# A change to a kernel

A Trainium2 kernel in raw Bass for eight cores. Each change is traced through the code before it is run; then its result is given, and at the end why.

## The inputs

From the reference program:

~~~python
kernel_name = 'mk_seq_postln_d1_jaxref_2048_b321e4'
~~~

The reference program's inputs, by name, type and shape, before any split over the cores:

~~~text
L0_attn_hidden_states: float32 [8, 2048, 2048]
L0_attn_q_a_w: float32 [1536, 2048]
L0_attn_q_a_ln_w: float32 [1536]
L0_attn_q_b_w: float32 [3072, 1536]
L0_attn_kv_a_w: float32 [576, 2048]
L0_attn_kv_a_ln_w: float32 [512]
L0_attn_kv_b_w: float32 [4096, 512]
L0_attn_o_w: float32 [2048, 2048]
L0_ffn_gate_w: float32 [5632, 2048]
L0_ffn_up_w: float32 [5632, 2048]
L0_ffn_down_w: float32 [2048, 5632]
L0_ffn_gate_s: float32 [5632]
L0_ffn_up_s: float32 [5632]
L0_ffn_down_s: float32 [2048]
~~~

## The kernel

This version passes the check below. Parts that the changes do not touch are left out, as marked.

~~~python
import numpy as np
from contextlib import ExitStack
import concourse.bass as bass
import concourse.mybir as mybir
from concourse.bass_utils import run_bass_kernel_spmd
F32 = mybir.dt.float32
BF16 = mybir.dt.bfloat16
AX = mybir.AxisListType.X
AF = mybir.ActivationFunctionType
ALU = mybir.AluOpType
D = 2048
H = 16
NOPE, ROPE, VD = 128, 64, 128
QHD = NOPE + ROPE
QL = 1536
LAT = 512
KVA = LAT + ROPE
# ... lines 18 to 20 left out
DC = D // 128
QLC = QL // 128
LATC = LAT // 128
IC = INTER // 128
HALF = IC // 2
NEG = -1.0e30
def after(eng, sem, count):
    if count > 0:
        eng.wait_ge(sem, count)
def open_sems(nc, es, names):
    return [es.enter_context(nc.semaphore(n)) for n in names.split()]
def latent(nc, io, T, S):
    NP = S // 512
    NX = 7
    NR = 3
# ... lines 36 to 48 stand in the diff
        cRotT = sb("cRotT", [128, 128])
        rot32 = sb("rot32", [128, 128], F32)
        ones = sb("ones32", [128, 128], F32)
        rbc = sb("rbc", [128, S], F32)
        kcos = sb("kcos", [64, 512], F32)
        ksin = sb("ksin", [64, 512], F32)
# ... lines 55 to 58 left out
        rc = sb("rc", [128, 512], F32)
        P = [es.enter_context(nc.psum_tensor(f"pL{b}", [128, 512], F32)) for b in range(8)]
        pC, pK, pS, pQ = P[0:4], P[4], P[5], P[6:8]
        t1, t2 = sq, [accC, accQ]
        raw = [kraw[:].bitcast(BF16)[:, i * 512:(i + 1) * 512] for i in range(2)]
        w_in = open_sems(nc, es, " ".join(f"l_w{j}" for j in range(LATC + 1 + QLC)))
        x_in = open_sems(nc, es, " ".join(f"l_x{j}" for j in range(NX)))
        qb_in = open_sems(nc, es, " ".join(f"l_qb{j}" for j in range(NR)))
        (consts, casts, kc_in, init, xquad, c_mm, k_mm, q_mm, sumc_mm, rot_mm, sumq_mm, sqc, accc, sqq, accq, rqa_ok,
         msc, rootc, rc_ok, c_out, kraw_ok, kr1, kr2, kpe_ok, msq, rootq, rbc_ok, prod, q_out, raw_ok, qrot, r1, r2,
         r3) = open_sems(
# ... lines 70 to 76 left out
        with nc.Block(no_gpsimd_drain=True) as blk:
            @blk.gpsimd
            def _(gp):
# ... lines 80 to 108 left out
            def _(sp):
                sp.dma_start(out=qln[:], in_=io["qaln_cols"]).then_inc(consts, 16)
                sp.dma_start(out=kln[:], in_=io["kvln_cols"]).then_inc(consts, 16)
                sp.dma_start(out=rot32[:], in_=io["rotT"]).then_inc(consts, 16)
                for t in range(NP):
                    after(sp, kpe_ok, t)
                    sp.dma_start(out=kcos[:], in_=io["cos_fm2"][0:64, t * 512:(t + 1) * 512]).then_inc(kc_in, 16)
                    sp.dma_start(out=ksin[:], in_=io["sin_fm2"][0:64, t * 512:(t + 1) * 512]).then_inc(kc_in, 16)
            @blk.tensor
            def _(pe):
                def group(t, ps, w, width, done, last=False):
                    for d in range(DC):
# ... lines 121 to 123 left out
                        mm = pe.matmul(ps, w[:, d * width:(d + 1) * width], xq[n % NX][:, (d % 4) * 512:(d % 4 + 1) * 512],
# ... lines 125 to 166 left out
                for m, (n, ch, piece) in enumerate(items):
# ... lines 168 to 172 left out
                    for k in range(QLC):
                        mm = pe.matmul(pC[m % 4][:], qbw[n % NR][:, k * 128:(k + 1) * 128],
# ... lines 175 to 183 left out
            def _(act):
                act.wait_ge(consts, 48)
                for t in range(NP):
                    for j in range(LATC):
                        act.wait_ge(c_mm, LATC * t + j + 1)
                        if j == 0:
                            after(act, sumc_mm, t)
                            dst = accC
                        else:
                            dst = sq[j % 2]
# ... lines 194 to 201 left out
                    for j in range(QLC):
# ... lines 203 to 207 left out
                        if j == 0:
                            after(act, sumq_mm, t)
                            dst = accQ
                        else:
                            dst = sq[j % 2]
# ... lines 213 to 222 left out
                for m, (n, ch, piece) in enumerate(items):
                    if ch >= 16:
# ... lines 225 to 227 left out
                        act.activation(raw[r % 2], pC[m % 4][:], AF.Copy).then_inc(raw_ok, 1)
            @blk.vector
            def _(dve):
                dve.memset(ones[:], 1.0).then_inc(init, 1)
                dve.memset(kraw[64:128, :], 0.0).then_inc(init, 1)
                dve.memset(kpe_lo[64:128, :], 0.0).then_inc(init, 1)
                dve.wait_ge(consts, 48)
                def norm_q(t):
                    piece = rbc[:, t * 512:(t + 1) * 512]
                    dve.wait_ge(sumq_mm, t + 1)
                    dve.tensor_scalar(piece, pS[:], QHD / QL, EPS_RMS * QHD,
                                      op0=ALU.mult, op1=ALU.add).then_inc(msq, 1)
                    dve.wait_ge(rootq, t + 1)
                    dve.reciprocal(piece, piece).then_inc(rbc_ok, 1)
                for t in range(NP):
                    tok = slice(t * 512, (t + 1) * 512)
                    for j in range(LATC):
                        if t > 0 and j == 0:
                            norm_q(t - 1)
                        dve.wait_ge(sqc, LATC * t + j + 1)
                        if j > 0:
                            after(dve, accc, (LATC - 1) * t + j - 1)
# ... lines 250 to 252 left out
                    for j in range(QLC):
                        m = QLC * t + j
                        if j == 1:
                            dve.wait_ge(sumc_mm, t + 1)
                            after(dve, c_out, LATC * t)
                            dve.tensor_scalar(rc[:], pS[:], 1.0 / LAT, EPS_RMS,
                                              op0=ALU.mult, op1=ALU.add).then_inc(msc, 1)
                            dve.wait_ge(rootc, t + 1)
# ... lines 261 to 268 stand in the diff
                            dve.tensor_add(accQ[:], accQ[:], sq[j % 2][:]).then_inc(accq, 1)
                        if j == 3:
                            dve.wait_ge(rot_mm, t + 1)
                            dve.tensor_mul(kcos[:], pK[0:64, :], kcos[:]).then_inc(kr1, 1)
                            dve.tensor_mul(ksin[:], pS[0:64, :], ksin[:]).then_inc(kr2, 1)
                            dve.wait_ge(kr1, t + 1)
                            dve.wait_ge(kr2, t + 1)
                            dve.tensor_add(kpe_lo[0:64, tok], kcos[:], ksin[:]).then_inc(kpe_ok, 1)
                def finish_rope(m):
                    _, ch, piece = items[m]
                    r = pe_count(m)
                    tok = slice(piece * 512, (piece + 1) * 512)
                    dve.wait_ge(qrot, r + 1)
                    dve.tensor_mul(t2[r % 2][:], pK[:], sinf[:, tok]).then_inc(r2, 1)
# ... lines 283 to 289 stand in the diff
                    if m == 0:
                        norm_q(NP - 1)
# ... lines 292 to 298 stand in the diff
                        dve.tensor_mul(t1[pe_count(m) % 2][:], pC[m % 4][:], cosf[:, tok]).then_inc(q_out, 1)
                    if m > 0 and items[m - 1][1] >= 16:
                        dve.wait_ge(q_out, m)
                        finish_rope(m - 1)
                dve.wait_ge(q_out, len(items))
# ... lines 304 to 525 stand in the diff
        def sb(name, shape, dt=BF16):
            return es.enter_context(nc.sbuf_tensor(name, list(shape), dt))
        ow = sb("ow_bf", [128, DC * D])
        x2 = sb("x2", [128, D], F32)
        x1tm = [sb(f"x1tm{i}", [128, D]) for i in range(2)]
# ... lines 531 to 533 left out
        pOP = es.enter_context(nc.psum_tensor("pOP", [128, D], F32))
        pTR = es.enter_context(nc.psum_tensor("pTR4", [128, 512], F32))
        stage, stats, cI, OX = T["stage"], T["stats"], T["cI"], T["OX"]
        (st0, st1, cast, own0, own1, own_cast, x_in0, x_in1, prod, resid, sums, negmean, mean, square, var, recip,
         root, applied, xpose, xevict, x1_st0, x1_st1) = open_sems(
            nc, es, "a4_st0 a4_st1 a4_cast a4_own0 a4_own1 a4_own_cast a4_x_in0 a4_x_in1 a4_prod a4_resid a4_sums"
            " a4_negmean a4_mean a4_square a4_var a4_recip a4_root a4_applied a4_xpose a4_xevict a4_x1_st0 a4_x1_st1")
        x1_st = [x1_st0, x1_st1]
        landed, own_landed, x_in = [st0, st1], [own0, own1], [x_in0, x_in1]
        with nc.Block(no_gpsimd_drain=True) as blk:
            @blk.sync
            def _(sp):
                n = 0
                for d in range(0, DC, 2):
                    for c in range(0, D, 512):
                        after(sp, cast, n - 1)
                        sp.dma_start(out=stage[n % 2][:], in_=io["ow_l"][d][:, c:c + 512]).then_inc(landed[n % 2], 16)
                        n += 1
            @blk.gpsimd
            def _(gp):
                def store(t):
                    gp.wait_ge(applied, t + 1)
                    gp.dma_start(out=T["x1_rows"][t * 128:(t + 1) * 128, :],
                                 in_=x1tm[t % 2][:]).then_inc(x1_st[t % 2], 16)
                for t in range(TC):
                    after(gp, resid, t - 1)
                    gp.dma_start(out=xst[t % 2][:], in_=io["x"][t * 128:(t + 1) * 128, :]).then_inc(x_in[t % 2], 16)
                    if t > 0:
                        store(t - 1)
                store(TC - 1)
                for par in range(2):
                    gp.wait_ge(x1_st[par], 16 * (TC // 2))
            @blk.tensor
            def _(pe):
                def transposes(t):
                    pe.wait_ge(applied, t + 1)
                    for d4 in range(4):
                        after(pe, xevict, 4 * t + d4)
                        for dd in range(4):
                            c = (d4 * 4 + dd) * 128
                            mm = pe.matmul(pTR[:, dd * 128:(dd + 1) * 128], x1tm[t % 2][:, c:c + 128], cI[:],
                                           start=True, stop=True)
                        mm.then_inc(xpose, 1)
                for t in range(TC):
                    after(pe, resid, t)
                    for hv in range(DC):
# ... lines 580 to 584 left out
                        for j in range(4):
                            mm = pe.matmul(pOP[:, j * 512:(j + 1) * 512],
# ... lines 587 to 594 left out
            def _(act):
                m = 0
                for d in range(1, DC, 2):
                    for c in range(0, D, 1024):
                        after(act, own_cast, m - 1)
                        act.dma_start(out=own[m % 2][:], in_=io["ow_l"][d][:, c:c + 1024]).then_inc(own_landed[m % 2], 16)
                        act.wait_ge(own_landed[m % 2], 16 * (m // 2 + 1))
                        act.copy(ow[:, d * D + c:d * D + c + 1024], own[m % 2][:]).then_inc(own_cast, 1)
                        m += 1
                for t in range(TC):
                    act.wait_ge(negmean, t + 1)
                    act.wait_ge(resid, t + 1)
                    after(act, root, t)
                    act.activation(junk[:], x2[:], AF.Square, bias=stats[:, 11:12],
                                   accum_out=stats[:, 12:13]).then_inc(square, 1)
                    act.wait_ge(recip, t + 1)
                    act.activation(stats[:, 13:14], stats[:, 13:14], AF.Sqrt).then_inc(root, 1)
# ... lines 612 to 649 left out
def ffn(nc, io, T, S, out_hbm):
    NG = 2
    GT = S // NG
    TB = GT // 128
    HT = GT // 2
    DP = D // 512
    QT = IC // 4
    R = 6
    PG = 2 * IC + DP * QT
    with ExitStack() as es:
        def sb(name, shape, dt=BF16):
            return es.enter_context(nc.sbuf_tensor(name, list(shape), dt))
        h_fm = sb("h_fm", [128, IC * GT])
        ring = [sb(f"fw{i}", [128, D]) for i in range(R)]
# ... lines 664 to 672 left out
        P = [es.enter_context(nc.psum_tensor(f"pF{b}", [128, 512], F32)) for b in range(8)]
        OX = T["OX"]
# ... lines 675 to 690 left out
        with nc.Block(no_gpsimd_drain=True) as blk:
            @blk.gpsimd
            def _(gp):
                for n in range(NG * PG):
                    m = n - R
                    if m >= 0:
                        grp, i = m // PG, m % PG
                        if i < 2 * IC:
                            gp.wait_ge(gate_mm if i % 2 == 0 else up_mm, 2 * (grp * IC + i // 2) + 2)
                        else:
                            dp, q = (i - 2 * IC) // QT, (i - 2 * IC) % QT
                            if q == QT - 1:
                                gp.wait_ge(down_mm, TB * (grp * DP + dp + 1))
                            else:
                                gp.wait_ge(down_q, (grp * DP + dp) * (QT - 1) + q + 1)
                    i = n % PG
                    if i < 2 * IC:
                        src = io["gate_l"][i // 2] if i % 2 == 0 else io["up_l"][i // 2]
                    else:
                        src = io["down_q"][i - 2 * IC]
                    gp.dma_start(out=ring[n % R][:], in_=src).then_inc(slots[n % R], 16)
# ... lines 712 to 750 left out
            def _(pe):
                def take_tile(n):
                    pe.wait_ge(slots[n % R], 16 * (n // R + 1))
                for grp in range(NG):
# ... lines 755 to 771 left out
                    for dp in range(DP):
                        for q in range(QT):
                            n = grp * PG + 2 * IC + dp * QT + q
                            take_tile(n)
                            for hf in range(2):
                                for i4 in range(4):
                                    ii = 4 * q + i4
                                    for tc in range(4 * hf, 4 * hf + 4):
# ... lines 780 to 783 left out
                                        mm = pe.matmul(P[tc][:], h_fm[:, ii * GT + tc * 128:ii * GT + (tc + 1) * 128],
# ... lines 785 to 791 left out
            def _(act):
                act.wait_ge(scales, 48)
                for grp in range(NG):
                    for ii in range(IC):
                        for half in range(2):
                            m = 2 * (grp * IC + ii) + half
                            act.wait_ge(gate_mm, m + 1)
                            after(act, hdn, m - 1)
                            act.activation(sil[half][:], P[4 * (ii % 2) + half][:], AF.Silu,
                                           scale=gates[:, ii:ii + 1]).then_inc(silu, 1)
                    act.wait_ge(var_ok, grp + 1)
                    act.activation(rstd[:], rstd[:], AF.Sqrt).then_inc(root, 1)
                act.wait_ge(nmr_ok, NG)
                act.wait_ge(rstd_ok, NG)
                for tc in range(1, TB, 2):
                    row = OXf[:, tc * D:(tc + 1) * D]
                    act.activation(row, row, AF.Identity, bias=nmr[:, tc:tc + 1],
                                   scale=rstd[:, tc:tc + 1]).then_inc(row_act, 1)
                    act.wait_ge(row_act, tc // 2 + 1)
                    act.dma_start(out=out_hbm[GT + tc * 128:GT + (tc + 1) * 128, :], in_=row).then_inc(stored_act, 16)
                act.wait_ge(stored_act, 16 * (TB // 2))
            @blk.vector
            def _(dve):
                dve.wait_ge(scales, 48)
                for grp in range(NG):
# ... lines 817 to 831 left out
                    for dp in range(DP):
# ... lines 833 to 835 left out
                        for tc in range(TB):
                            dve.wait_ge(down_mm, e + tc + 1)
                            dve.tensor_tensor(piece(grp, dp, tc), P[tc][:], dsb[:, dp * 512:(dp + 1) * 512],
                                              ALU.mult).then_inc(evict, 1)
# ... lines 840 to 844 left out
                        for tc in range(TB):
                            dve.wait_ge(added, e + tc + 1)
                            s = (tc * DP + dp) * 6
                            dve.bn_stats(bst[:, s:s + 6], piece(grp, dp, tc)).then_inc(stat, 1)
                    dve.wait_ge(stat, TB * DP * (grp + 1))
# ... lines 850 to 855 left out
                    dve.tensor_scalar(rstd[:], var, 1.0, EPS_LN, op0=ALU.mult, op1=ALU.add).then_inc(var_ok, 1)
                    dve.wait_ge(root, grp + 1)
                    dve.reciprocal(rstd[:], rstd[:]).then_inc(rstd_ok, 1)
                    dve.wait_ge(rstd_ok, grp + 1)
                    dve.scalar_tensor_tensor(nmr[:], mean, -1.0, rstd[:], op0=ALU.mult,
                                             op1=ALU.mult).then_inc(nmr_ok, 1)
                for tc in range(0, TB, 2):
                    row = OXf[:, tc * D:(tc + 1) * D]
                    dve.tensor_scalar(row, row, mv[:, 2 * tc:2 * tc + 1], rstd[:, tc:tc + 1],
                                      op0=ALU.subtract, op1=ALU.mult).then_inc(row_ok, 1)
def build_program(S=2048):
    assert S % 512 == 0
    nc = bass.Bass("TRN2", target_bir_lowering=False)
# ... lines 869 to 875 stand in the diff
        "cos_fm2": [128, S], "sin_fm2": [128, S],
    }
    io = {k: nc.dram_tensor(k, s, F32, kind="ExternalInput").ap() for k, s in shapes.items()}
    out_hbm = nc.dram_tensor("out", [S, D], F32, kind="ExternalOutput").ap()
    with ExitStack() as es:
        def sb(stack, name, shape, dt=BF16, **kw):
            return stack.enter_context(nc.sbuf_tensor(name, list(shape), dt, **kw))
        T = {"x1_rows": nc.dram_tensor("x1_rows", [S, D], BF16).ap(),
             "x2_rows": nc.dram_tensor("x2_rows", [S // 2, D], F32).ap()}
        T["cI"] = sb(es, "cI", [128, 128])
        T["cMask"] = sb(es, "cMask", [128, 128])
# ... lines 887 to 907 stand in the diff
    qb = inputs["L0_attn_q_b_w"]
    kvb = inputs["L0_attn_kv_b_w"]
    gate_w = inputs["L0_ffn_gate_w"]
    up_w = inputs["L0_ffn_up_w"]
    down_w = inputs["L0_ffn_down_w"]
    o_w = inputs["L0_attn_o_w"]
    d = {}
    d["qa_t"] = ac(inputs["L0_attn_q_a_w"].reshape(QLC, 128, DC, 128).transpose(0, 3, 2, 1).reshape(QLC, 128, D))
    kva = inputs["L0_attn_kv_a_w"]
    d["kva_t"] = ac(kva[:LAT].reshape(LATC, 128, DC, 128).transpose(0, 3, 2, 1).reshape(LATC, 128, D))
    d["kpe_t"] = ac(kva[LAT:].reshape(ROPE, DC, 128).transpose(2, 1, 0).reshape(128, DC * ROPE))
    nope = [qb[h * QHD:h * QHD + NOPE] for h in range(H)]
    rope = [np.concatenate([qb[h * QHD + NOPE:(h + 1) * QHD] for h in (p, p + H // 2)], 0) for p in range(H // 2)]
    d["qb_t"] = ac(np.stack(nope + rope).reshape(24, 128, QLC, 128).transpose(0, 3, 2, 1).reshape(24, 128, QL))
    kk = np.stack([kvb[h * 256:h * 256 + 128] for h in range(H)], 0)
# ... lines 923 to 930 stand in the diff
    d["up_l"] = ac(up_w.reshape(IC, 128, DC, 128).transpose(0, 3, 2, 1)
                   .reshape(IC, 128, D))
    d["down_q"] = ac(down_w.T.reshape(IC // 4, 4, 128, 4, 512).transpose(3, 0, 2, 1, 4)
                     .reshape(IC, 128, D))
    d["qaln_cols"] = ac(inputs["L0_attn_q_a_ln_w"].reshape(QLC, 128).T)
    d["kvln_cols"] = ac(inputs["L0_attn_kv_a_ln_w"].reshape(LATC, 128).T)
    d["gates_c"] = ac(inputs["L0_ffn_gate_s"].reshape(IC, 128).T)
    d["ups_c"] = ac(inputs["L0_ffn_up_s"].reshape(IC, 128).T)
    d["downs_b"] = ac(np.broadcast_to(inputs["L0_ffn_down_s"][None, :], (128, D)))
# ... lines 940 to 963 left out
def kernel(**inputs):
    x = np.asarray(inputs["L0_attn_hidden_states"])
    B, S, _ = x.shape
# ... lines 967 to 978 left out
~~~

## The check

Each version is built for the chip and then run in the instruction-level simulator with its race detector on. The run must end, and the outputs must be finite and agree with the reference within bounds. A version can fail by a data race, a semaphore race, a deadlock, NaN or inf, wrong values, a read of memory that it has not written, or a refusal by the build. The simulator fills memory that was never written with NaN and refuses most reads of bytes that still belong to an earlier tile.

## Change 1, to the kernel above

~~~diff
--- before.py
+++ after.py
@@ -36,13 +36,14 @@
     with ExitStack() as es:
         def sb(name, shape, dt=BF16):
             return es.enter_context(nc.sbuf_tensor(name, list(shape), dt))
-        Q_all, rqa, c_fm, kpe_lo, cI, cMask = T["Q_all"], T["rqa_fm"], T["c_fm"], T["kpe_lo"], T["cI"], T["cMask"]
+        OX, Qp, c_fm, kpe_lo, cI, cMask = T["OX"], T["Qp"], T["c_fm"], T["kpe_lo"], T["cI"], T["cMask"]
+        rqa = sb("rqa_fm", [128, QLC * S])
         qln, kln = T["qln_c"], T["kln_c"]
-        qa_w = [Q_all[:, j * D:(j + 1) * D] for j in range(QLC)]
-        kv_w = [Q_all[:, (QLC + j) * D:(QLC + j + 1) * D] for j in range(LATC)]
-        pe_w = Q_all[:, (QLC + LATC) * D:(QLC + LATC) * D + DC * ROPE]
-        x0 = (QLC + LATC) * D + DC * ROPE
-        xq = [Q_all[:, x0 + i * 2048:x0 + (i + 1) * 2048] for i in range(NX)]
+        qa_w = [OX[:, j * D:(j + 1) * D] for j in range(QLC)]
+        kv_w = [OX[:, (QLC + j) * D:(QLC + j + 1) * D] for j in range(LATC)]
+        pe_w = Qp[:, 0:DC * ROPE]
+        x0 = DC * ROPE
+        xq = [Qp[:, x0 + i * 2048:x0 + (i + 1) * 2048] for i in range(NX)]
         qbw = [sb(f"qbw{i}", [128, QL]) for i in range(NR)]
         cosf = sb("cosf", [128, S])
         sinf = sb("sinf", [128, S])
@@ -261,8 +262,9 @@
                             dve.reciprocal(rc[:], rc[:]).then_inc(rc_ok, 1)
                             dve.wait_ge(rc_ok, t + 1)
                             for l in range(LATC):
-                                dve.tensor_mul(c_fm[:, l * S + t * 512:l * S + (t + 1) * 512], pC[l][:],
-                                               rc[:]).then_inc(c_out, 1)
+                                dve.scalar_tensor_tensor(c_fm[:, l * S + t * 512:l * S + (t + 1) * 512], pC[l][:],
+                                                         kln[:, l:l + 1], rc[:], op0=ALU.mult,
+                                                         op1=ALU.mult).then_inc(c_out, 1)
                         dve.wait_ge(sqq, m + 1)
                         if j > 0:
                             after(dve, accq, (QLC - 1) * t + j - 1)
@@ -283,7 +285,8 @@
                     dve.wait_ge(r2, r + 1)
                     dve.tensor_add(t2[r % 2][:], t2[r % 2][:], t1[r % 2][:]).then_inc(r3, 1)
                     dve.wait_ge(r3, r + 1)
-                    dve.tensor_mul(Q_all[:, ch * S + piece * 512:ch * S + (piece + 1) * 512], t2[r % 2][:], rbc[:, tok])
+                    dve.tensor_mul(Qp[:, (ch - 16) * S + piece * 512:(ch - 16) * S + (piece + 1) * 512], t2[r % 2][:],
+                                   rbc[:, tok])
                 dve.wait_ge(casts, 80)
                 for m, (n, ch, piece) in enumerate(items):
                     tok = slice(piece * 512, (piece + 1) * 512)
@@ -292,7 +295,7 @@
                         dve.wait_ge(rbc_ok, NP)
                     dve.wait_ge(prod, m + 1)
                     if ch < 16:
-                        dve.tensor_mul(Q_all[:, ch * S + piece * 512:ch * S + (piece + 1) * 512], pC[m % 4][:],
+                        dve.tensor_mul(OX[:, ch * S + piece * 512:ch * S + (piece + 1) * 512], pC[m % 4][:],
                                        rbc[:, tok]).then_inc(q_out, 1)
                     else:
                         dve.wait_ge(raw_ok, pe_count(m) + 1)
@@ -304,222 +307,264 @@
                 finish_rope(len(items) - 1)
 def attention(nc, io, T, S):
     TC, NP = S // 128, S // 512
+    NE, ND = 4, 4
+    ROWS = H * TC
     with ExitStack() as es:
         def sb(name, shape, dt=BF16):
             return es.enter_context(nc.sbuf_tensor(name, list(shape), dt))
         def ps(name, shape):
             return es.enter_context(nc.psum_tensor(name, list(shape), F32))
-        kfm = sb("kfm", [128, S])
-        vtm = sb("vtm", [128, S])
-        kvw = [sb(f"kvw3_{i}", [128, LAT]) for i in range(3)]
-        Ebuf = [sb(f"Ebuf{i}", [128, S]) for i in range(2)]
-        PTsb = [sb(f"PTsb{i}", [128, 512]) for i in range(2)]
-        Dg = [sb(f"Dg{i}", [128, 128]) for i in range(2)]
-        pPT = [ps("pPT0", [128, 512]), ps("pPT1", [128, 512])]
-        pS = ps("pS", [128, S])
-        pX = ps("pX", [128, 512])
-        pO = ps("pO", [128, 512])
-        ring = [(pS, r * 512) for r in range(NP)] + [(pX, 0)]
-        NR = len(ring)
-        stage, stats, cI, cMask, kln = T["stage"], T["stats"], T["cI"], T["cMask"], T["kln_c"]
-        c_fm, kpe, Q_all, OX = T["c_fm"], T["kpe_lo"], T["Q_all"], T["OX"]
-        (st0, st1, kvcast, kprod, k_out, vprod, v_out, score, mx, negmax, expd, rowsum, rsum, diag, ptr, pt_out,
-         pv, o_out, kpe_mv, kpe_hi) = open_sems(
-            nc, es, "a3_st0 a3_st1 a3_kvcast a3_kprod a3_k_out a3_vprod a3_v_out a3_score a3_mx a3_negmax"
-            " a3_expd a3_rowsum a3_rsum a3_diag a3_ptr a3_pt_out a3_pv a3_o_out a3_kpe_mv a3_kpe_hi")
-        landed = [st0, st1]
+        kfm = [sb(f"kfm{i}", [128, S]) for i in range(2)]
+        vt = [sb(f"vt{i}", [128, TC * 256]) for i in range(2)]
+        kw = [sb(f"kw{i}", [128, LAT]) for i in range(2)]
+        vw = [sb(f"vw{i}", [128, LATC * 256]) for i in range(2)]
+        E = [sb(f"E{i}", [128, S]) for i in range(NE)]
+        PT = [sb(f"PT{i}", [128, TC * 512]) for i in range(2)]
+        Dg = [sb(f"Dg{i}", [128, 128]) for i in range(ND)]
+        stat = sb("astat", [128, 4 * 8], F32)
+        pD = [ps(f"pD{i}", [128, 1024]) for i in range(3)]
+        pM = [ps(f"pM{i}", [128, 512]) for i in range(2)]
+        cI, cMask, c_fm, OX, Qp = T["cI"], T["cMask"], T["c_fm"], T["OX"], T["Qp"]
+        kpe = [T["kpe_lo"], sb("kpe_hi", [128, S])]
+        kw_in = open_sems(nc, es, "a_kw0 a_kw1")
+        vw_in = open_sems(nc, es, "a_vw0 a_vw1")
+        (score, mx, negmax, expd, summed, rsum, diag, turned, t_act, t_dve, kprod, k_out, vprod, v_out, pv, o_out,
+         khi_in, khi_zero) = open_sems(
+            nc, es, "a_score a_mx a_negmax a_expd a_summed a_rsum a_diag a_turned a_t_act a_t_dve a_kprod a_k_out"
+            " a_vprod a_v_out a_pv a_o_out a_khi_in a_khi_zero")
+        nseg = [1 if qc < 8 else 2 for qc in range(TC)]
+        segs = [sum(nseg[:qc]) for qc in range(TC + 1)]
         ngr = [qc // 4 + 1 for qc in range(TC)]
-        first = [sum(ngr[:qc]) for qc in range(TC + 1)]
-        G = first[TC]
+        grs = [sum(ngr[:qc]) for qc in range(TC + 1)]
+        odd = [sum(n // 2 for n in ngr[:qc]) for qc in range(TC + 1)]
+        def seg0(r):
+            return (r // TC) * segs[TC] + segs[r % TC]
+        def gr0(r):
+            return (r // TC) * grs[TC] + grs[r % TC]
+        def dve0(r):
+            return (r // TC) * odd[TC] + odd[r % TC]
+        def act0(r):
+            return gr0(r) - dve0(r)
+        def longs(r):
+            return (r // TC) * 8 + max(0, r % TC - 8)
         def width(qc, g):
-            return min(512, (qc + 1) * 128 - g * 512)
+            return min(1024, (qc + 1) * 128 - g * 1024)
+        def keys_at(s):
+            h, i = s // TC + 1, s % TC
+            return [(h, (i - 2) // 4)] if h < H and i % 4 == 2 else []
+        def values_at(s):
+            first = (0, 1, 3, 4, 5, 7, 8, 12)
+            p, i = s // (2 * TC) + 1, s % (2 * TC)
+            return ([(0, first.index(s))] if s in first else []) + (
+                [(p, (i - 9) // 2)] if p < H // 2 and i in range(9, 25, 2) else [])
+        def block_at(s):
+            n = (s - 6) // 4
+            return n if s % 4 == 2 and 0 <= n < H * NP else None
+        SLOTS = 4 * (H * NP - 1) + 7
+        bank_of, b = {}, 0
+        for j in range(NP):
+            bank_of["k", 0, j] = j % 2
+        for s in range(SLOTS):
+            r = s - 2
+            units = [(r, g) for g in range(ngr[r % TC])] if 0 <= r < ROWS else []
+            units += [("k", *u) for u in keys_at(s)] + [("v", *u) for u in values_at(s)]
+            for u in units:
+                b = 1 if block_at(s) is not None else 1 - b
+                bank_of[u] = b
         with nc.Block(no_gpsimd_drain=True) as blk:
-            @blk.sync
-            def _(sp):
-                for h in range(H):
-                    for j, src in enumerate((io["kvbk_l"][h], io["kvbv_l"][h])):
-                        n = 2 * h + j
-                        after(sp, kvcast, 4 * (n - 1))
-                        sp.dma_start(out=stage[n % 2][:], in_=src).then_inc(landed[n % 2], 16)
             @blk.gpsimd
             def _(gp):
-                gp.wait_ge(score, 8 * G)
-                gp.dma_start(out=kpe[64:128, :], in_=kpe[0:64, :]).then_inc(kpe_mv, 16)
+                gp.dma_start(out=kpe[1][64:128, :], in_=kpe[0][0:64, :]).then_inc(khi_in, 16)
+                for p in range(H // 2):
+                    for h in (2 * p, 2 * p + 1):
+                        after(gp, kprod, NP * (h - 1))
+                        gp.dma_start(out=kw[h % 2][:], in_=io["kvbk_l"][h]).then_inc(kw_in[h % 2], 16)
+                        if h % 2 == 0:
+                            after(gp, vprod, 8 * (p - 1))
+                            gp.dma_start(out=vw[p % 2][:], in_=io["kvbv_p"][p]).then_inc(vw_in[p % 2], 16)
+                gp.wait_ge(khi_in, 16)
             @blk.tensor
             def _(pe):
-                bank = [None, None]
+                freed = [None, None]
                 def take_bank(b):
-                    if bank[b] is not None:
-                        pe.wait_ge(bank[b][0], bank[b][1])
-                def keys(h):
-                    w = kvw[(2 * h) % 3]
-                    pe.wait_ge(kvcast, 8 * h + 4)
-                    for piece in range(NP):
-                        b = piece % 2
-                        take_bank(b)
+                    if freed[b] is not None:
+                        pe.wait_ge(*freed[b])
+                    return b
+                def keys(h, j):
+                    b = take_bank(bank_of["k", h, j])
+                    pe.wait_ge(kw_in[h % 2], 16 * (h // 2 + 1))
+                    for l in range(LATC):
+                        mm = pe.matmul(pM[b][:], kw[h % 2][:, l * 128:(l + 1) * 128],
+                                       c_fm[:, l * S + j * 512:l * S + (j + 1) * 512],
+                                       start=(l == 0), stop=(l == LATC - 1))
+                    mm.then_inc(kprod, 1)
+                    freed[b] = (k_out, h * NP + j + 1)
+                def values(p, j):
+                    b = take_bank(bank_of["v", p, j])
+                    pe.wait_ge(vw_in[p % 2], 16 * (p // 2 + 1))
+                    for t in (2 * j, 2 * j + 1):
                         for l in range(LATC):
-                            mm = pe.matmul(pPT[b][:], w[:, l * 128:(l + 1) * 128],
-                                           c_fm[:, l * S + piece * 512:l * S + (piece + 1) * 512],
+                            mm = pe.matmul(pM[b][:, (t % 2) * 256:(t % 2 + 1) * 256],
+                                           c_fm[:, l * S + t * 128:l * S + (t + 1) * 128],
+                                           vw[p % 2][:, l * 256:(l + 1) * 256],
                                            start=(l == 0), stop=(l == LATC - 1))
-                        mm.then_inc(kprod, 1)
-                        bank[b] = (k_out, h * NP + piece + 1)
-                def values(h):
-                    w = kvw[(2 * h + 1) % 3]
-                    pe.wait_ge(kvcast, 8 * h + 8)
-                    for t in range(TC):
-                        b = t % 2
-                        take_bank(b)
-                        for l in range(LATC):
-                            mm = pe.matmul(pPT[b][:, 0:128], c_fm[:, l * S + t * 128:l * S + (t + 1) * 128],
-                                           w[:, l * 128:(l + 1) * 128], start=(l == 0), stop=(l == LATC - 1))
-                        mm.then_inc(vprod, 1)
-                        bank[b] = (v_out, h * TC + t + 1)
-                def scores(h, qc):
-                    pch = 16 + h % 8
-                    if h == 8 and qc == 0:
-                        pe.wait_ge(kpe_hi, 1)
-                    for g in range(ngr[qc]):
-                        n, i = width(qc, g), h * G + first[qc] + g
-                        rt, off = ring[i % NR]
-                        pe.wait_ge(k_out, h * NP + g + 1)
-                        after(pe, expd, i - NR + 1)
-                        pe.matmul(rt[:, off:off + n], Q_all[:, h * S + qc * 128:h * S + (qc + 1) * 128],
-                                  kfm[:, g * 512:g * 512 + n], start=True, stop=False)
-                        if g == ngr[qc] - 1:
-                            m = off + (qc % 4) * 128
-                            pe.matmul(rt[:, m:m + 128], cI[:], cMask[:], start=False, stop=False)
-                        pe.matmul(rt[:, off:off + n], Q_all[:, pch * S + qc * 128:pch * S + (qc + 1) * 128],
-                                  kpe[:, g * 512:g * 512 + n], start=False, stop=True).then_inc(score, 1)
-                def weigh(h, qc):
-                    for b0 in range(ngr[qc]):
-                        i, sl = h * G + first[qc] + b0, b0 % 2
-                        kts = range(4 * b0, min(4 * b0 + 4, qc + 1))
-                        pe.wait_ge(diag, h * TC + qc + 1)
-                        take_bank(sl)
-                        for bb, kt in enumerate(kts):
-                            mm = pe.matmul(pPT[sl][:, bb * 128:(bb + 1) * 128],
-                                           Ebuf[qc % 2][:, kt * 128:(kt + 1) * 128], Dg[qc % 2][:],
-                                           start=True, stop=True)
-                        mm.then_inc(ptr, 1)
-                        bank[sl] = (pt_out, i + 1)
-                        if b0 > 0:
-                            apply(h, qc, b0 - 1)
-                    apply(h, qc, ngr[qc] - 1)
-                def apply(h, qc, b0):
-                    i, sl = h * G + first[qc] + b0, b0 % 2
-                    pe.wait_ge(pt_out, i + 1)
-                    if b0 == 0:
-                        pe.wait_ge(v_out, (h + 1) * TC)
-                        after(pe, o_out, h * TC + qc)
-                    kts = range(4 * b0, min(4 * b0 + 4, qc + 1))
-                    for bb, kt in enumerate(kts):
-                        mm = pe.matmul(pO[:, 0:128], vtm[:, kt * 128:(kt + 1) * 128],
-                                       PTsb[sl][:, bb * 128:(bb + 1) * 128],
-                                       start=(kt == 0), stop=(kt == qc))
-                    mm.then_inc(pv, 1)
-                keys(0)
-                values(0)
-                for h in range(H):
-                    for qc in range(TC + 2):
-                        if qc < TC:
-                            scores(h, qc)
-                        if qc >= 2:
-                            weigh(h, qc - 2)
-                        if qc == TC and h + 1 < H:
-                            keys(h + 1)
-                    if h + 1 < H:
-                        values(h + 1)
+                    mm.then_inc(vprod, 1)
+                    freed[b] = (v_out, p * 8 + j + 1)
+                def scores(r, g):
+                    h, qc = r // TC, r % TC
+                    if r >= ROWS or g >= nseg[qc]:
+                        return
+                    k, pch, i = kfm[h % 2], h % 8, seg0(r) + g
+                    if r == 8 * TC:
+                        pe.wait_ge(khi_in, 16)
+                        pe.wait_ge(khi_zero, 1)
+                    after(pe, expd, i - 2)
+                    for c in range(g * 1024, g * 1024 + width(qc, g), 512):
+                        n = min(512, (qc + 1) * 128 - c)
+                        bank = pD[i % 3][:, c - g * 1024:c - g * 1024 + n]
+                        pe.wait_ge(k_out, h * NP + c // 512 + 1)
+                        pe.matmul(bank, OX[:, h * S + qc * 128:h * S + (qc + 1) * 128], k[:, c:c + n],
+                                  start=True, stop=False)
+                        if c + n == (qc + 1) * 128:
+                            o = qc * 128 - g * 1024
+                            pe.matmul(pD[i % 3][:, o:o + 128], cI[:], cMask[:], start=False, stop=False)
+                        mm = pe.matmul(bank, Qp[:, pch * S + qc * 128:pch * S + (qc + 1) * 128],
+                                       kpe[h // 8][:, c:c + n], start=False, stop=True)
+                    mm.then_inc(score, 1)
+                def transposes(s, g):
+                    r = s - 2
+                    if not 0 <= r < ROWS or g >= ngr[r % TC]:
+                        return
+                    qc = r % TC
+                    b = take_bank(bank_of[r, g])
+                    pe.wait_ge(diag, r + 1)
+                    for kt in range(4 * g, min(4 * g + 4, qc + 1)):
+                        mm = pe.matmul(pM[b][:, (kt % 4) * 128:(kt % 4 + 1) * 128], E[r % NE][:, kt * 128:(kt + 1) * 128],
+                                       Dg[r % ND][:], start=True, stop=True)
+                    mm.then_inc(turned, 1)
+                    freed[b] = (t_dve, dve0(r) + g // 2 + 1) if g % 2 else (t_act, act0(r) + g // 2 + 1)
+                def apply(s, half):
+                    n = block_at(s)
+                    if n is None:
+                        return
+                    h, qb = n // NP, n % NP
+                    if half == 0:
+                        take_bank(0)
+                        pe.wait_ge(t_act, act0(4 * n + 4))
+                        after(pe, t_dve, dve0(4 * n + 4))
+                        pe.wait_ge(v_out, 8 * (h // 2) + 2 * qb + 2)
+                    last = 4 * qb + 3
+                    for kt in range(half * 2 * (qb + 1), (half + 1) * 2 * (qb + 1)):
+                        q0 = max(0, kt - 4 * qb) * 128
+                        v0 = kt * 256 + (h % 2) * 128
+                        mm = pe.matmul(pM[0][:, q0:512], vt[(h // 2) % 2][:, v0:v0 + 128],
+                                       PT[n % 2][:, kt * 512 + q0:(kt + 1) * 512], start=(kt == 0), stop=(kt == last))
+                    if half == 1:
+                        mm.then_inc(pv, 1)
+                        freed[0] = (o_out, n + 1)
+                for j in range(NP):
+                    keys(0, j)
+                for s in range(SLOTS):
+                    scores(s, 0)
+                    transposes(s, 0)
+                    apply(s, 0)
+                    transposes(s, 1)
+                    scores(s, 1)
+                    transposes(s, 2)
+                    apply(s, 1)
+                    transposes(s, 3)
+                    for h, j in keys_at(s):
+                        keys(h, j)
+                    for p, j in values_at(s):
+                        values(p, j)
+            @blk.scalar
+            def _(act):
+                def copy_turned(s, g):
+                    r = s - 2
+                    if not 0 <= r < ROWS or g >= ngr[r % TC]:
+                        return
+                    qc, n = r % TC, r // 4
+                    k = min(4, qc + 1 - 4 * g)
+                    act.wait_ge(turned, gr0(r) + g + 1)
+                    after(act, pv, n - 1)
+                    dst = PT[n % 2][:].rearrange("p (k q) -> p k q", q=512)
+                    act.copy(dst[:, 4 * g:4 * g + k, (qc % 4) * 128:(qc % 4 + 1) * 128],
+                             pM[bank_of[r, g]][:, 0:k * 128].rearrange("p (k q) -> p k q", q=128)).then_inc(t_act, 1)
+                for s in range(SLOTS):
+                    copy_turned(s, 0)
+                    if s < ROWS:
+                        qc, c0 = s % TC, 8 * (s % 4)
+                        act.wait_ge(negmax, s + 1)
+                        if s >= NE:
+                            act.wait_ge(turned, gr0(s - NE + 1))
+                        for g in range(nseg[qc]):
+                            i, n = seg0(s) + g, width(qc, g)
+                            act.activation(E[s % NE][:, g * 1024:g * 1024 + n], pD[i % 3][:, 0:n], AF.Exp,
+                                           bias=stat[:, c0 + 2:c0 + 3],
+                                           accum_out=stat[:, c0 + 3 + g:c0 + 4 + g]).then_inc(expd, 1)
+                    copy_turned(s, 2)
+                    if block_at(s) is not None:
+                        n = block_at(s)
+                        act.wait_ge(pv, n + 1)
+                        act.copy(OX[:, (n // NP) * S + (n % NP) * 512:(n // NP) * S + (n % NP + 1) * 512],
+                                 pM[0][:]).then_inc(o_out, 1)
+                    for p, j in values_at(s):
+                        act.wait_ge(vprod, 8 * p + j + 1)
+                        act.copy(vt[p % 2][:, j * 512:(j + 1) * 512], pM[bank_of["v", p, j]][:]).then_inc(v_out, 1)
             @blk.vector
             def _(dve):
-                def load_weights(n):
-                    h, j = n // 2, n % 2
-                    dve.wait_ge(landed[n % 2], 16 * (n // 2 + 1))
-                    if n >= 3:
-                        if j == 0:
-                            dve.wait_ge(vprod, (h - 1) * TC)
-                        else:
-                            dve.wait_ge(kprod, h * NP)
-                    for l in range(LATC):
-                        dve.tensor_scalar_mul(kvw[n % 3][:, l * 128:(l + 1) * 128],
-                                              stage[n % 2][:, l * 128:(l + 1) * 128],
-                                              kln[:, l:l + 1]).then_inc(kvcast, 1)
-                def keys(h):
-                    for piece in range(NP):
-                        dve.wait_ge(kprod, h * NP + piece + 1)
-                        dve.tensor_copy(kfm[:, piece * 512:(piece + 1) * 512], pPT[piece % 2][:]).then_inc(k_out, 1)
-                    if h + 1 < H:
-                        load_weights(2 * h + 2)
-                def values(h):
-                    for t in range(TC):
-                        dve.wait_ge(vprod, h * TC + t + 1)
-                        dve.tensor_copy(vtm[:, t * 128:(t + 1) * 128], pPT[t % 2][:, 0:128]).then_inc(v_out, 1)
-                    if h + 1 < H:
-                        load_weights(2 * h + 3)
-                load_weights(0)
-                load_weights(1)
-                keys(0)
-                values(0)
-                for h in range(H):
-                    if h == 8:
-                        dve.wait_ge(kpe_mv, 16)
-                        dve.memset(kpe[0:64, :], 0.0).then_inc(kpe_hi, 1)
-                    for qc in range(TC + 2):
-                        if qc == TC and h + 1 < H:
-                            keys(h + 1)
-                        if qc >= TC:
-                            continue
-                        par, c = 11 * (qc % 2), h * TC + qc
-                        after(dve, expd, h * G + first[qc - 1] if qc > 0 else h * G)
-                        for g in range(ngr[qc]):
-                            i = h * G + first[qc] + g
-                            rt, off = ring[i % NR]
-                            dve.wait_ge(score, i + 1)
-                            dve.reduce_max(stats[:, par + g:par + g + 1], rt[:, off:off + width(qc, g)],
-                                           axis=AX).then_inc(mx, 1)
-                        dve.wait_ge(mx, h * G + first[qc + 1])
-                        dve.reduce_max(stats[:, par + 4:par + 5], stats[:, par:par + ngr[qc]],
-                                       axis=AX, negate=True).then_inc(negmax, 1)
-                        dve.wait_ge(expd, h * G + first[qc + 1])
-                        dve.reduce_sum(stats[:, par + 9:par + 10], stats[:, par + 5:par + 5 + ngr[qc]],
-                                       axis=AX).then_inc(rowsum, 1)
-                        dve.wait_ge(rowsum, c + 1)
-                        dve.reciprocal(stats[:, par + 10:par + 11], stats[:, par + 9:par + 10]).then_inc(rsum, 1)
-                        dve.wait_ge(rsum, c + 1)
-                        if c >= 2:
-                            dve.wait_ge(ptr, h * G + first[qc - 1] if qc >= 2 else (h - 1) * G + first[TC - 1 + qc])
-                        dve.tensor_scalar_mul(Dg[qc % 2][:], cI[:], stats[:, par + 10:par + 11]).then_inc(diag, 1)
-                    if h + 1 < H:
-                        values(h + 1)
-            @blk.scalar
-            def _(act):
-                def weigh(h, qc):
-                    for b0 in range(ngr[qc]):
-                        i, sl = h * G + first[qc] + b0, b0 % 2
-                        n = 128 * (min(4 * b0 + 4, qc + 1) - 4 * b0)
-                        act.wait_ge(ptr, i + 1)
-                        if b0 >= 2:
-                            act.wait_ge(pv, i - 1)
-                        else:
-                            after(act, pv, h * G + first[qc])
-                        act.copy(PTsb[sl][:, 0:n], pPT[sl][:, 0:n]).then_inc(pt_out, 1)
-                    act.wait_ge(pv, h * G + first[qc + 1])
-                    act.copy(OX[:, h * S + qc * 128:h * S + (qc + 1) * 128], pO[:, 0:128]).then_inc(o_out, 1)
-                for h in range(H):
-                    for qc in range(TC + 2):
-                        if qc >= 2:
-                            weigh(h, qc - 2)
-                        if qc >= TC:
-                            continue
-                        par, c = 11 * (qc % 2), h * TC + qc
-                        if c >= 2:
-                            act.wait_ge(ptr, h * G + first[qc - 1] if qc >= 2 else (h - 1) * G + first[TC - 1 + qc])
-                        act.wait_ge(negmax, c + 1)
-                        for g in range(ngr[qc]):
-                            i, n = h * G + first[qc] + g, width(qc, g)
-                            rt, off = ring[i % NR]
-                            act.activation(Ebuf[qc % 2][:, g * 512:g * 512 + n], rt[:, off:off + n], AF.Exp,
-                                           bias=stats[:, par + 4:par + 5],
-                                           accum_out=stats[:, par + 5 + g:par + 6 + g]).then_inc(expd, 1)
+                def key_piece(h, j):
+                    dve.wait_ge(kprod, h * NP + j + 1)
+                    dve.tensor_copy(kfm[h % 2][:, j * 512:(j + 1) * 512], pM[bank_of["k", h, j]][:]).then_inc(k_out, 1)
+                def copy_turned(s, g):
+                    r = s - 2
+                    if not 0 <= r < ROWS or g >= ngr[r % TC]:
+                        return
+                    qc, n = r % TC, r // 4
+                    k = min(4, qc + 1 - 4 * g)
+                    dve.wait_ge(turned, gr0(r) + g + 1)
+                    after(dve, pv, n - 1)
+                    dst = PT[n % 2][:].rearrange("p (k q) -> p k q", q=512)
+                    dve.tensor_copy(dst[:, 4 * g:4 * g + k, (qc % 4) * 128:(qc % 4 + 1) * 128],
+                                    pM[bank_of[r, g]][:, 0:k * 128].rearrange("p (k q) -> p k q", q=128)).then_inc(t_dve, 1)
+                def row_max(r, g):
+                    if r >= ROWS or g >= nseg[r % TC]:
+                        return
+                    qc, c0 = r % TC, 8 * (r % 4)
+                    i, n = seg0(r) + g, width(qc, g)
+                    dve.wait_ge(score, i + 1)
+                    if nseg[qc] == 1:
+                        dve.reduce_max(stat[:, c0 + 2:c0 + 3], pD[i % 3][:, 0:n], axis=AX, negate=True).then_inc(negmax, 1)
+                        return
+                    dve.reduce_max(stat[:, c0 + g:c0 + g + 1], pD[i % 3][:, 0:n], axis=AX).then_inc(mx, 1)
+                    if g == 1:
+                        dve.wait_ge(mx, 2 * (longs(r) + 1))
+                        dve.reduce_max(stat[:, c0 + 2:c0 + 3], stat[:, c0:c0 + 2], axis=AX, negate=True).then_inc(negmax, 1)
+                def inverse_sum(r):
+                    if not 0 <= r < ROWS:
+                        return
+                    qc, c0 = r % TC, 8 * (r % 4)
+                    dve.wait_ge(expd, seg0(r) + nseg[qc])
+                    tot = stat[:, c0 + 3:c0 + 4]
+                    if nseg[qc] == 2:
+                        dve.tensor_add(tot, tot, stat[:, c0 + 4:c0 + 5]).then_inc(summed, 1)
+                        dve.wait_ge(summed, longs(r) + 1)
+                    dve.reciprocal(stat[:, c0 + 5:c0 + 6], tot).then_inc(rsum, 1)
+                    dve.wait_ge(rsum, r + 1)
+                    if r >= ND:
+                        dve.wait_ge(turned, gr0(r - ND + 1))
+                    dve.tensor_scalar_mul(Dg[r % ND][:], cI[:], stat[:, c0 + 5:c0 + 6]).then_inc(diag, 1)
+                dve.memset(kpe[1][0:64, :], 0.0).then_inc(khi_zero, 1)
+                for j in range(NP):
+                    key_piece(0, j)
+                for s in range(SLOTS):
+                    row_max(s, 0)
+                    copy_turned(s, 1)
+                    row_max(s, 1)
+                    inverse_sum(s - 1)
+                    copy_turned(s, 3)
+                    for h, j in keys_at(s):
+                        key_piece(h, j)
 def out_projection(nc, io, T, S):
     TC = S // 128
     with ExitStack() as es:
@@ -869,7 +914,7 @@
     shapes = {
         "x": [S, D], "xq": [S // 128, 128, D], "qa_t": [QLC, 128, D], "kva_t": [LATC, 128, D],
         "kpe_t": [128, DC * ROPE], "qb_t": [24, 128, QL],
-        "kvbk_l": [H, 128, LAT], "kvbv_l": [H, 128, LAT], "ow_l": [DC, 128, D],
+        "kvbk_l": [H, 128, LAT], "kvbv_p": [H // 2, 128, 2 * LAT], "ow_l": [DC, 128, D],
         "gate_l": [IC, 128, D], "up_l": [IC, 128, D], "down_q": [IC, 128, D], "qaln_cols": [128, QLC],
         "kvln_cols": [128, LATC], "gates_c": [128, IC], "ups_c": [128, IC], "downs_b": [128, D],
         "ident": [128, 128], "mask": [128, 128], "rotT": [128, 128],
@@ -887,21 +932,17 @@
         T["stats"] = sb(es, "stats", [128, 22], F32)
         T["qln_c"] = sb(es, "qln_c", [128, QLC], F32)
         T["kln_c"] = sb(es, "kln_c", [128, LATC], F32)
-        right = ExitStack()
+        T["OX"] = sb(es, "OX", [128, DC * S], side="right")
         with ExitStack() as phA:
             T["c_fm"] = sb(phA, "c_fm", [128, LATC * S])
             T["kpe_lo"] = sb(phA, "kpe_lo", [128, S])
-            T["Q_all"] = sb(phA, "Q_all", [128, 24 * S])
-            T["rqa_fm"] = sb(right, "rqa_fm", [128, QLC * S], side="right")
+            T["Qp"] = sb(phA, "Qp", [128, 8 * S])
             latent(nc, io, T, S)
-            right.close()
-            T["stage"] = [sb(phA, f"stage{i}", [128, 512], F32) for i in range(2)]
-            T["OX"] = sb(right, "OX", [128, DC * S], side="right")
             attention(nc, io, T, S)
-        T["stage"] = [sb(es, f"stage_o{i}", [128, 512], F32) for i in range(2)]
-        out_projection(nc, io, T, S)
+        with ExitStack() as phO:
+            T["stage"] = [sb(phO, f"stage{i}", [128, 512], F32) for i in range(2)]
+            out_projection(nc, io, T, S)
         ffn(nc, io, T, S, out_hbm)
-        right.close()
     return nc
 def _host_prep(inputs, S=2048):
     ac = np.ascontiguousarray
@@ -923,8 +964,8 @@
     vv = np.stack([kvb[h * 256 + 128:(h + 1) * 256] for h in range(H)], 0)
     d["kvbk_l"] = ac(kk.transpose(0, 2, 1).reshape(H, LATC, 128, 128)
                      .transpose(0, 2, 1, 3).reshape(H, 128, LAT))
-    d["kvbv_l"] = ac(vv.transpose(0, 2, 1).reshape(H, LATC, 128, 128)
-                     .transpose(0, 2, 1, 3).reshape(H, 128, LAT))
+    d["kvbv_p"] = ac(vv.transpose(0, 2, 1).reshape(H // 2, 2, LATC, 128, 128)
+                     .transpose(0, 3, 2, 1, 4).reshape(H // 2, 128, 2 * LAT))
     d["ow_l"] = ac(o_w.T.reshape(DC, 128, D))
     d["gate_l"] = ac(gate_w.reshape(IC, 128, DC, 128).transpose(0, 3, 2, 1)
                      .reshape(IC, 128, D))
~~~

### Trace

Step 1, hunks in order.
- Latent header: `qa_w`, `kv_w` move to `OX`; `pe_w`, `xq` to `Qp`; `rqa` becomes local.
- `c_fm` write: `tensor_mul` becomes `scalar_tensor_tensor` with `kln[:, l:l + 1]`.
- Rope and nope writes: targets `Qp[(ch - 16) * S ...]` and `OX[ch * S ...]`.
- Attention: rewritten. `pD` (3 x 2 banks), `pM` (2 banks), double `kfm`, `vt`, `kw`, `vw`, `PT`, four `E`, four `Dg`, a slot schedule, new semaphores.
- `build_program`: `kvbv_p` input, `OX` allocated early on the right, `Qp`, `stage` only for the output projection.
- Host prep: `kvbv_p` packs two heads.

Step 2, latent addresses. `OX` has 16 * 2048 = 32768 columns; twelve `qa_w` and four `kv_w` tiles of 2048 fill it exactly. `Qp` has 16384 columns; 1024 + 7 * 2048 = 15360 fit. The old `Q_all` split at 16 * S gives the same offsets, so each later Q write overlaps the same weight tile or x slot as before. The relation between accesses is unchanged.

Step 3, the `c_fm` operands. `pC[l]` is the only PSUM tensor input, `rc` is in SBUF, and `kln` is a [128, 1] fp32 scalar. The Trainium skill's PSUM page allows one PSUM tensor input for VectorE. `kln` arrives under `consts`, and `dve.wait_ge(consts, 48)` covers all three loads. The weight copies no longer apply `kln`, so it is applied once. Closed.

Step 4, space in attention, bytes per partition. Long-lived: `OX` 65536, `c_fm` 16384, `kpe_lo` 4096, `Qp` 32768, small constants 664: 119448. Local: `kfm` 8192, `vt` 16384, `kw` 2048, `vw` 4096, `E` 16384, `PT` 32768, `Dg` 1024, `stat` 128, `kpe_hi` 4096: 85120. Sum 204568, against about 208 KiB usable by the skill's SBUF page. It fits with about 8 KiB left. PSUM: 3 * 4 KiB + 2 * 2 KiB = 16 KiB, exactly full.

Step 5, the value layout. `vv` goes to (pair, latent-in-chunk, chunk, head-in-pair, vd), so `vw[:, l * 256:(l + 1) * 256]` holds both heads of chunk l. `vt` column `kt * 256 + (h % 2) * 128` matches. The fp32 to bf16 cast loads are issued from GpSimd, as the skill requires.

Step 6, `pD` reuse. Segment i waits `after(pe, expd, i - 2)`, so segment i-3 has been exponentiated, and its maximum was read before that through `negmax`. Rows 8 and 9 have two segments, so `seg0(10)` = 8 + 4 = 12.

Step 7, does the value schedule agree with its counters? The waits use `8 * p + j + 1`, which requires values to be produced in order (0,0)...(0,7), (1,0)... . `values_at` gives pair 0 at `first = (0, 1, 3, 4, 5, 7, 8, 12)`: slot 8 is j = 6 and slot 12 is j = 7. Pair 1 has p = s // 32 + 1 = 1 and i = s, with `i in range(9, 25, 2)`: slot 9 is (1,0), slot 11 is (1,1).
The issue order is therefore (0,0) to (0,6), then (1,0) at slot 9, (1,1) at slot 11, and only then (0,7) at slot 12. The order is broken.

Step 8, the counts at slot 9. Slots 0 to 8 give seven `vprod` increments. The PE's `values(1, 0)` adds the eighth. ScalarE at the end of slot 9 executes `act.wait_ge(vprod, 8 * p + j + 1)` = 9. With 8 present, ScalarE stops there. The ninth increment belongs to (1,1) in PE slot 11. Can the PE reach slot 11 without ScalarE?

Step 9, banks. Slot 6 is a block slot, (6 - 6) // 4 = 0, so its units leave b = 1. Slot 7, row 5 with two groups: banks 0, 1, then value (0,5) in 0. Slot 8, row 6: 1, 0, value (0,6) in 1. Slot 9, row 7: 0, 1, value (1,0) in 0. So the PE records `freed[0] = (v_out, 9)`.

Step 10, the PE in slot 10. `scores(10, 0)` needs `expd` 10; ScalarE has finished rows 0 to 9, that is 12 segments, so it passes. `transposes(10, 0)` uses bank 1, last freed by VectorE's copy of (7,1), and row 8's `diag` comes from `inverse_sum(8)` in slot 9. Passes. `block_at(10)` = 1, so `apply(10, 0)` runs `take_bank(0)` and waits for `v_out` >= 9. ScalarE has made only seven value copies and is held before the eighth. Nothing else increments `v_out`, and only later PE work increments `vprod`.
The cycle is closed: ScalarE waits for a PE instruction behind `take_bank(0)`, and the PE waits for ScalarE's copy. VectorE then stalls at `row_max(10, 1)`. GpSimd increments neither semaphore.

Step 11, could timing avoid it? Both queues execute these waits in program order, and the values 9 and 9 are constants from the Python loops. No schedule supplies the missing increment.

Step 12, could something fail earlier, in slots 0 to 9? Value waits up to (0,6) are in order, 1 to 7. Block 0 at slot 6 needs `v_out` 2, produced in slots 0 and 1. Keys of head 1 at slots 2 and 6 use `k_out` counts 5 and 6 in order. `kpe_hi` is not read until row 128. `Dg` and `E` reuse wait on `turned` for the row four back. `PT` reuse waits `pv` n-1. The two 256-column halves of a value bank are sequential groups, so the second `start` clears bits of a finished group. `stat` columns repeat every four rows; row r's `inverse_sum` waited on its `expd` before row r+4 is written. No earlier fault appears.

Step 13, weighing. The out-of-order pair-1 values at slots 9 and 11 make a wait that cannot be met, certain on every schedule, in the first head. Space, latent overlap and operand rules all close. Left-out latent lines do not touch this cycle. The forecast is a deadlock between ScalarE's `vprod` wait for 9 and the PE's `v_out` wait for 9.

Verdict before the run: it deadlocks (chance of passing: 3 in 100).

### Result

The version deadlocked.

~~~text
DeadlockException: Deadlock detected!
simulate(): machine quiescent with 5 timeline(s) still parked — deadlock:
  Core 0: PE waits for ACT, ACT waits for PE.
  Core 0: PE is stuck at I-4553 (EventSemaphore, just after kernel.py:442): a_v_out (Sem178) is 7 and must be >= 9. ACT I-12281 (TensorCopy, kernel.py:513) would add 1, but comes 1 instruction after I-12280, where ACT is stuck; 56 more instructions would add to it.
  Core 0: ACT is stuck at I-12280 (EventSemaphore, just before kernel.py:513): a_vprod (Sem177) is 8 and must be >= 9. PE I-4622 (Matmult, kernel.py:407) would add 1, but comes 69 instructions after I-4553, where PE is stuck; 55 more instructions would add to it.
  Core 0: PL is stuck at I-4245 (EventSemaphore, just before kernel.py:381): a_kprod (Sem175) is 6 and must be >= 8. PE I-4584 (Matmult, kernel.py:397) would add 1, but comes 31 instructions after I-4553, where PE is stuck; 57 more instructions would add to it.
  Core 0: DVE is stuck at I-14608 (EventSemaphore, just before kernel.py:528): a_turned (Sem172) is 13 and must be >= 14. PE I-4566 (Matmult, kernel.py:442) would add 1, but comes 13 instructions after I-4553, where PE is stuck; 626 more instructions would add to it.
  Core 0: SP is stuck at I-17978 (EventSemaphore, just before kernel.py:595): barrier_Pool_Activation_PE_DVE_SP_release (Sem97) is 0 and must be >= 1. PL I-17980 (EventSemaphore, just before kernel.py:605) would add 4, but comes 41 instructions after I-4245, where PL is stuck; 2 more instructions would add to it.
~~~

## Trying a fix

Steps 7 to 10 found this fault. PE at I-4553 is `take_bank(0)` in slot 10, with `a_v_out` 7 and 9 needed; ScalarE at I-12280 is the slot 9 value copy, with `a_vprod` 8 and 9 needed. PL, DVE and SP only wait behind them.

~~~diff
--- before.py
+++ after.py
@@ -357,5 +357,5 @@
             p, i = s // (2 * TC) + 1, s % (2 * TC)
             return ([(0, first.index(s))] if s in first else []) + (
-                [(p, (i - 9) // 2)] if p < H // 2 and i in range(9, 25, 2) else [])
+                [(p, (i - 13) // 2)] if p < H // 2 and i in range(13, 29, 2) else [])
         def block_at(s):
             n = (s - 6) // 4
~~~

Pair 1 now starts at slot 13, after (0,7) in slot 12, so production order matches every count. Each later pair ends at offset 27, before its first block at slot 32p + 6, and its `vt` half was last read by slot 32(p-1) + 2. `bank_of` follows the same function, and odd slots avoid block and key slots. Space is unchanged. The remaining risk is a fault past slot 10 that the deadlock hid. Chance of passing: 88 in 100.

The patched version passed the check.

The run confirms the cure: issue order now matches the counts, and nothing later in the kernel failed the check; the patched version was not run on a chip. The patch adds no wait and keeps the rest of the change. It gives up four slots of lead: pieces of pair 1 and later pairs end at offset 27 instead of 23, with the pair's first block at slot 32p + 6. `keys_at` already issues its pieces in count order.

## Why change 1 failed

The deciding rule is that a semaphore counts increments without knowing which piece made them, and a queue stays at an unmet wait; the code and the message give it. Counts of the form `8 * p + j + 1` therefore need pieces issued in (p, j) order. Before the change, `values(h)` issued all pieces of a head in one loop, so order and count could not part. A chip would hang too (not run): the same waits are in its instruction streams, and the Trainium skill's page on debugging hangs names unsatisfiable waits as a cause.

The trace in hindsight. Steps 7 to 10 decided it, and their slot order, counts and bank hold.

Step 10 is false in one place: "VectorE then stalls at `row_max(10, 1)`". In a slot VectorE runs `copy_turned(s, 1)` before `row_max(s, 1)`. For row 8 that copy waits for `turned` of 12 + 2 = 14, and the message shows 13 against 14. The cycle does not depend on it.

The failing run stopped in the first head, so it could not test what follows. The patched version ran to the end and passed, so the deadlock hid no second fault that the check finds.

To carry over. When a hand-made slot schedule feeds cumulative semaphore counts and a wait stands for one piece, list the issue order over all slots, above all where one group ends and the next begins, and check that it equals the order in which the waits count.
